# A change to a kernel

A Trainium2 kernel in raw Bass. Each change is traced through the code before it is run; then its result is given, and at the end why.

## The inputs

The reference program's inputs, by name, type and shape:

~~~text
x: float32 [64, 32, 512]
ctx_1024: float32 [64, 257, 512]
mask_Bx1x1xS2_fk0: float32 [64, 1, 1, 257]
L0_xattn_Wq: float32 [512, 512]
L0_xattn_bq: float32 [512]
L0_xattn_Wk: float32 [512, 512]
L0_xattn_bk: float32 [512]
L0_xattn_Wv: float32 [512, 512]
L0_xattn_bv: float32 [512]
L0_xattn_Wo: float32 [512, 512]
L0_xattn_bo: float32 [512]
L0_attn_in_proj_w: float32 [512, 2048]
L0_attn_conv_w: float32 [1024, 1, 4]
L0_attn_conv_b: float32 [1024]
L0_attn_x_proj_w: float32 [1024, 33]
L0_attn_dt_w: float32 [1024]
L0_attn_dt_b: float32 [1024]
L0_attn_A_log: float32 [1024, 16]
L0_attn_D: float32 [1024]
L0_attn_out_proj_w: float32 [1024, 512]
L0_ffn_w1: float32 [2048, 512]
L0_ffn_b1: float32 [2048]
L0_ffn_w2: float32 [512, 2048]
L0_ffn_b2: float32 [512]
~~~

## The kernel

This version passes the check below. Parts that the changes do not touch are left out, as marked.

~~~python
from contextlib import ExitStack
import concourse.bass as bass
import numpy as np
from concourse import mybir
P = 128
ALU = mybir.AluOpType
ACT = mybir.ActivationFunctionType
AX = mybir.AxisListType
F32 = mybir.dt.float32
BF16 = mybir.dt.bfloat16
RMAX = bass.bass_isa.ReduceOp.max
B, S, D = 64, 32, 512
KEYS = 257
H, DEPTH = 16, 32
DI, NS, TAPS = 1024, 16, 4
FF = 2048
DC, IC, FC = D // P, DI // P, FF // P
# ... lines 18 to 28 left out
def wait(engine, semaphore, value):
    if isinstance(value, int) and value <= 0:
        return
    engine.wait_ge(semaphore, value)
def perceiver_kernel(nc, x, ctx_kv, mask, Wq, bq, Wk, bk, Wv, bv, Wo, bo, Win, conv_w, conv_b, Wx,
                     dt_w, dt_b, A_log, Dskip, Wout, w1, b1, w2, b2, ident_f, ident_b, out):
    x_rows = x.rearrange("b s d -> (b s) d")
    out_rows = out.rearrange("b s d -> (b s) d")
    mask_rows = mask.rearrange("b x y k -> (b x y) k")
    bias_dram = nc.dram_tensor("bias_dram", [B, D], F32, kind="Internal").ap()
    bcd_dram = nc.dram_tensor("bcd_dram", [2 * NS + 1, P], F32, kind="Internal").ap()
# ... lines 40 to 44 left out
    with ExitStack() as ctx:
        def sem(name):
            return ctx.enter_context(nc.semaphore(name))
        bank = [ctx.enter_context(nc.psum_tensor(f"bank{i}", [P, 512], F32)) for i in range(8)]
        def keep(name, shape, dt=F32):
            return ctx.enter_context(nc.sbuf_tensor(name, shape, dt))
        idf = keep("idf", [P, P])
# ... lines 52 to 65 left out
        wx_sb = sb("wx_sb", [P, IC, 2 * NS + 1])
# ... lines 67 to 71 left out
        A_sb = sb("A_sb", [P, IC, NS])
# ... lines 73 to 81 left out
        bcd = sb("bcd", [2 * NS + 1, P])
        before_rows = taken[0]
        BC = sb("BC", [P, 2 * NS + 1, P])
# ... lines 85 to 105 left out
        dA = sb("dA", [P, 2, NS * BT, S])
        hb = sb("hb", [P, 2, NS, P])
# ... lines 108 to 170 left out
        k_copied = sem("k_copied")
# ... lines 172 to 193 left out
        ln_rstd = [sem(f"ln_rstd{i}") for i in range(3)]
        ln_done = [sem(f"ln_done{i}") for i in range(3)]
        xn2T_psum = sem("xn2T_psum")
        xn2T_copied = sem("xn2T_copied")
        in_psum = sem("in_psum")
        xpad_ready = sem("xpad_ready")
        xpad_zeroed = sem("xpad_zeroed")
        zs_ready = sem("zs_ready")
        tap_done = sem("tap_done")
        conv_done = sem("conv_done")
        xs_ready = sem("xs_ready")
# ... lines 205 to 211 stand in the diff
        u_ready = sem("u_ready")
        dA_ready = sem("dA_ready")
        scan_step = sem("scan_step")
        hb_added = sem("hb_added")
        sum_step = sem("sum_step")
        xsD_ready = sem("xsD_ready")
        y_step = sem("y_step")
        y_ready = sem("y_ready")
        out_psum = sem("out_psum")
        x2_ready = sem("x2_ready")
        x1_kept = sem("x1_kept")
        x2_stored = sem("x2_stored")
        max_step = sem("max_step")
        xn3T_psum = sem("xn3T_psum")
        xn3T_copied = sem("xn3T_copied")
        xn3_stored = sem("xn3_stored")
        wf_loaded = [sem(f"wf_loaded{i}") for i in range(4)]
        w_max = sem("w_max")
# ... lines 230 to 245 left out
        hq_ready = sem("hq_ready")
        y_psum = sem("y_psum")
        row_step = sem("row_step")
        row_prep = sem("row_prep")
        xb_ready = sem("xb_ready")
        b1_loaded = sem("b1_loaded")
        f_scaled = sem("f_scaled")
        fmax_step = sem("fmax_step")
        o_ready = sem("o_ready")
        x2_loaded = [sem(f"x2_loaded{q}") for q in range(4)]
        out_stored = [sem("out_stored0"), sem("out_stored1")]
# ... lines 257 to 271 stand in the diff
        def schedule(part, engine):
            part.load_context(0)
            part.kv_transpose(0, 0)
            part.load_context(1)
            part.kv_values(0, 0)
            part.kv_values(0, 1)
            part.kv_keys(0, None, None, None, None, False)
            part.keys_copy(0, 0)
# ... lines 280 to 285 stand in the diff
            part.q_spread(0)
            def interval(ta, tm, to, more):
                here, front, back = ta is not None, tm is not None, to is not None
                for b in range(BT):
                    following = here and (b < BT - 1 or more)
                    g = ta * BT + b if here else None
                    keys = DC * (g + 2) if following else 0
                    def place(name):
                        if back:
                            part.decays(to, FINISH_DECAYS.get((b, name), ()))
                            part.scans(to, FINISH.get((b, name), ()))
                        if front:
                            part.decays(tm, BEGIN_DECAYS.get((b, name), ()))
                            part.scans(tm, BEGIN.get((b, name), ()))
                        if not front and not back:
# ... lines 301 to 306 stand in the diff
                    if here:
                        part.scores(g, ta, b, to)
                    if following:
                        part.kv_transpose(g + 1, ta + 2 if b == BT - 1 else 0)
                        if not isinstance(g, int) or g + 2 < B:
# ... lines 312 to 323 stand in the diff
                    place("m")
                    if b == 2 and front:
                        part.rows_load(tm, 0)
                        part.mamba_steps(tm)
                    if b == 2 and here and more:
                        part.ln_q_rows(ta + 1)
                    if b == 3 and back:
                        part.out_rows(to)
                    if b == 3 and here and more:
                        part.q_product(ta + 1)
                        part.q_spread(ta + 1)
                    if following:
                        part.kv_keys(g + 1, b, ta, tm, to, more)
                        part.keys_copy(g + 1, 0)
                    if here:
                        part.normalise(g)
                    if b == 0 and front:
                        part.mamba_rows(tm)
# ... lines 342 to 344 left out
                    if b == 0 and front:
                        part.mamba_transpose(tm, keys)
                    if b == 0 and here:
                        part.transpose_p(g)
                    if b == 0 and front:
                        part.mamba_in(tm, keys)
                    place("t")
                    if b == 0 and front:
                        part.mamba_pad(tm)
                        if not here:
                            part.weights_transpose(0)
                    if b == 2 and front:
                        part.mamba_softplus(tm)
                        part.mamba_gate(tm, keys)
                    place("b")
                    if b > 0 and here:
                        part.transpose_p(g)
                    if b == 0 and front:
                        part.mamba_taps(tm)
                    if b == 1 and front:
                        part.mamba_silu(tm)
                        if not here:
                            part.weights_transpose(1)
                    place("p")
                    if b == 3 and front:
                        part.mamba_skip(tm)
                    if b == 2 and front:
                        part.rows_load(tm, 1)
# ... lines 373 to 378 stand in the diff
                        part.mamba_gated(to)
                    if b == 2 and front:
                        part.mamba_dt(tm)
                    if here:
                        part.weigh_values(g, ta, b)
                    if b == 2 and here and not front:
                        part.bias_table()
                    place("w")
                    if b == 2 and back:
                        part.mamba_out(to)
                    if following:
                        part.kv_values(g + 1, 1)
                    if b == 2 and here and more:
                        part.q_transpose(ta + 1)
                    if b == 2 and front:
                        part.gate_silu(tm)
                    place("d")
                    if b == 1 and front:
                        part.mamba_bcd(tm, keys)
                    if b == 2 and back and not front:
                        part.ffn_prefetch()
                    if b == 2 and back:
                        part.out_sum(to)
                        part.out_norm(to)
                    place("e")
                    if b == 3 and front:
                        part.mamba_keep(tm)
                    if b == 3 and back:
                        part.out_transpose(to, keys)
                    if b == 3 and here:
                        part.wo_product(ta, keys)
# ... lines 410 to 414 left out
            interval(NT - 1, NT - 2, NT - 3, False)
            interval(None, NT - 1, NT - 2, False)
            interval(None, None, NT - 1, False)
        class Part:
            def load_context(self, g): pass
            def weights_prepare(self, b, name): pass
            def weights_load(self): pass
            def weights_transpose(self, i): pass
            def kv_transpose(self, g, rows): pass
            def kv_keys(self, g, b, ta, tm, to, more): pass
            def keys_copy(self, g, j): pass
# ... lines 426 to 431 stand in the diff
            def q_spread(self, t): pass
            def residual(self, t): pass
            def load_bias(self, t): pass
            def bias_table(self): pass
            def scores(self, g, t, b, to): pass
            def softmax(self, g): pass
            def normalise(self, g): pass
            def transpose_p(self, g): pass
            def weigh_values(self, g, t, b): pass
            def wo_product(self, t, keys): pass
            def x1_write(self, t): pass
            def mamba_norm(self, t): pass
            def mamba_rows(self, t): pass
            def mamba_transpose(self, t, keys): pass
            def mamba_in(self, t, keys): pass
            def mamba_pad(self, t): pass
            def mamba_taps(self, t): pass
            def mamba_conv(self, t): pass
            def mamba_silu(self, t): pass
            def mamba_gate(self, t, keys): pass
            def gate_silu(self, t): pass
# ... lines 453 to 458 stand in the diff
            def mamba_skip(self, t): pass
            def decays(self, t, halves): pass
            def scans(self, t, steps): pass
            def mamba_gated(self, t): pass
# ... lines 463 to 469 stand in the diff
            return bass.ds(t * P, P)
        def wT_in(n):
            return bank[2 + n % 4][:, 0:256].bitcast(BF16).rearrange("p (k q) -> p k q", k=4)
        def wT_out(n):
            if n < FC:
                return w1qT[:, :, n * P:(n + 1) * P]
            j, q = (n - FC) // 4, (n - FC) % 4
            return w2qT[:, 4 * q:4 * (q + 1), j * P:(j + 1) * P]
        def weight_piece(w, i):
            if i < 2:
                return w[0][FF // 2 * i:FF // 2 * (i + 1), :].rearrange("(i p) d -> p i d", p=P)
# ... lines 481 to 487 left out
        def tiles(n):
            return min(n, NT) if isinstance(n, int) else n
        def whole(c):
            return c == IC - 1
        def apart(engine):
            engine.sem_inc(passed, 1)
        KV_DMAS, EARLY_DMAS, OTHER_DMAS = 13, 3, 8
        @block.sync
        def _(sp):
            with nc.allow_non_contiguous_dma(reason="small vectors, once"):
                sp.dma_start(idf[:], ident_f).then_inc(kv_loaded, 16)
# ... lines 499 to 508 left out
            class Loads(Part):
                def load_context(self, g):
# ... lines 511 to 514 left out
                    sp.dma_start(maskb[:], mask_rows[g].partition_broadcast(P)).then_inc(mask_loaded, 16)
# ... lines 516 to 520 left out
                def load_bias(self, t):
                    if isinstance(t, int) and t == 0:
                        return
                    if isinstance(t, int) and t == 1:
                        sp.wait_ge(x1_ready, 1)
                    sp.wait_ge(xbo_ready, t)
                    self.bias_rows_load(t)
                def bias_rows_load(self, t):
                    for i in range(BT):
                        row = bias_dram[bass.ds(t * BT + i, 1), :].broadcast_to([S, D])
                        sp.dma_start(bo_sb[i * S:(i + 1) * S, :], row).then_inc(bias_loaded, 16)
                def load_x(self, t):
                    wait(sp, xbo_ready, t)
                    wait(sp, ln_done[0], t)
                    sp.dma_start(x_sb[:], x_rows[tile_rows(t), :]).then_inc(x_loaded, 16)
                    if isinstance(t, int) and t == 0:
                        rest_of_setup()
# ... lines 538 to 550 stand in the diff
                    apart(sp)
                    sp.dma_start(BC[:, NS * i:NS * (i + 1), :], bcd_dram[NS * i:NS * (i + 1)].partition_broadcast(P)
                                 ).then_inc(bc_loaded[i], 16)
                def out_sum(self, t):
                    sp.wait_ge(x2_ready, t + 1)
                    apart(sp)
                    sp.dma_start(x2_dram[tile_rows(t), :], x2[:]).then_inc(x2_stored, 16)
                def out_transpose(self, t, keys):
                    sp.wait_ge(xn3T_copied, t + 1)
                    apart(sp)
                    sp.dma_start(xn3_dram[:, :, tile_rows(t)], xn3T[:]).then_inc(xn3_stored, 16)
# ... lines 562 to 573 left out
                def weights_load(self):
                    sp.wait_ge(wo_psum, NT)
                    sp.wait_ge(x1_ready, NT)
                    for i in range(4):
                        sp.wait_ge(wq_stored[i], 16)
                    sp.dma_start(w1q, w1q_dram.rearrange("(i p) d -> p i d", p=P)).then_inc(wq_loaded[0], 16)
                    sp.dma_start(w2q, w2q_dram.rearrange("(j p) f -> p j f", p=P)).then_inc(wq_loaded[1], 16)
                    with nc.allow_non_contiguous_dma(reason="small vectors, once"):
                        sp.dma_start(fs[:, 0, :], b1.rearrange("(i p) -> p i", p=P)).then_inc(b1_loaded, 16)
                        sp.dma_start(sw2_dram.rearrange("o (j p) -> p (o j)", p=P), fs[:, 3, 0:DC]
                                     ).then_inc(sw2_stored, 16)
# ... lines 585 to 590 left out
            def rest_of_setup():
                sp.dma_start(wstage[1][:, DC * D:].rearrange("p (c n) -> p c n", n=D),
                             Wq.rearrange("(c p) n -> p c n", p=P)).then_inc(early_loaded, 16)
                sp.dma_start(bo_sb[:], bo.partition_broadcast(P)).then_inc(early_loaded, 16)
# ... lines 595 to 615 left out
            sp.dma_start(srow, sw2_dram[0].partition_broadcast(P)).then_inc(sw2_loaded, 16)
            sp.dma_start(brow, b2.partition_broadcast(P)).then_inc(sw2_loaded, 16)
            for q in range(4):
                sp.dma_start(x2r[:, q, :], x2_dram[tile_rows(q), :]).then_inc(x2_loaded[q], 16)
            def store_rows(j, q):
                sp.wait_ge(o_ready, j + 3)
                sp.dma_start(out_rows[tile_rows(j), :], orow[:, q % 2, :]).then_inc(out_stored[q % 2], 16)
# ... lines 623 to 631 left out
        def _(pe):
            pe.wait_ge(kv_loaded, 16 * KV_DMAS)
            pe.wait_ge(last_rows, 16)
            for c in range(DC):
                last = pe.transpose(bank[0][:, c * B:(c + 1) * B], ln_out[0:B, c * P:(c + 1) * P], idf[0:B, 0:B])
# ... lines 637 to 645 left out
            class Products(Part):
                def kv_transpose(self, g, rows):
                    wait(pe, v_copied, 2 * g)
                    wait(pe, xnT_copied, 1 if isinstance(g, int) and g == 1 else rows)
                    pe.wait_ge(ctx_loaded, 16 * (g + 1))
                    for i in range(2):
                        for c in (2 * i, 2 * i + 1):
                            for h in range(2):
                                at = (c % 2) * KF + h * P
                                last = pe.transpose(bank[i][:, at:at + P], ctx_sb[:, h, c * P:(c + 1) * P], idf[:])
                        last.then_inc(ctxT_psum, 1)
                def kv_keys(self, g, b, ta, tm, to, more):
                    wait(pe, k_copied, DC * g)
                    for j in range(2):
                        if b == 0 and j == 0 and to is not None:
                            wait(pe, xn3T_copied, to)
                        if b == 0 and j == 1:
                            wait(pe, x1_ready, ta)
                        if b == 1 and tm is not None:
# ... lines 665 to 670 stand in the diff
                            pe.wait_ge(q_ready, ta + 2)
                        for m in (2 * j, 2 * j + 1):
                            for c in range(DC):
                                if m == 0:
                                    pe.wait_ge(ctxT_copied, DC * g + c + 1)
                                last = pe.matmul(bank[6 + j][:, (m % 2) * KF:(m % 2 + 1) * KF],
                                                 wk_sb[:, c, m * P:(m + 1) * P], ctxT[:, c, :],
                                                 start=(c == 0), stop=(c == DC - 1))
                        last.then_inc(k_psum, 1)
                def kv_values(self, g, h):
                    pe.wait_ge(ctxT_copied, DC * (g + 1))
# ... lines 682 to 685 left out
                def scores(self, g, t, b, to):
                    if b == 0:
                        pe.wait_ge(q_ready, t + 1)
                    pe.wait_ge(k_copied, DC * (g + 1))
                    if isinstance(g, int) and g == 0:
                        pe.wait_ge(kcol_ready, 1)
                    if isinstance(g, int) and g == 3:
                        pe.wait_ge(bias_ready, 1)
                    wait(pe, o_copied, HC * g)
                    if b == 3 and to is not None:
                        pe.wait_ge(x2_ready, to + 1)
                    apart(pe)
# ... lines 698 to 704 left out
                def transpose_p(self, g):
                    for h in range(2):
                        for m in range(DC):
                            pe.wait_ge(p_ready, DC * g + m + 1)
                            last = pe.transpose(bank[2 + h][:, m * P:(m + 1) * P], Pr[:, m, h * P:(h + 1) * P], idf[:])
# ... lines 710 to 725 left out
                def wo_product(self, t, keys):
                    pe.wait_ge(o_copied, HC * BT * (t + 1))
                    wait(pe, k_copied, keys)
# ... lines 729 to 731 left out
                def q_transpose(self, t):
                    pe.wait_ge(ln_done[0], t + 1)
                    pe.wait_ge(v_copied, 1 if isinstance(t, int) and t == 0 else 2 * BT * t - 1)
                    for c in range(DC):
                        last = pe.transpose(bank[0][:, c * P:(c + 1) * P], ln_out[:, c * P:(c + 1) * P], idf[:])
                    last.then_inc(xnT_psum, 1)
                def q_product(self, t):
                    if isinstance(t, int) and t == 0:
                        pe.wait_ge(k_copied, DC)
                        pe.wait_ge(wq_scaled, DC + 1)
                    if not (isinstance(t, int) and t < 2):
# ... lines 743 to 749 left out
                def mamba_transpose(self, t, keys):
                    if isinstance(t, int) and t == 0:
                        pe.wait_ge(w_loaded, 16 * OTHER_DMAS)
                    pe.wait_ge(ln_done[1], t + 1)
                    wait(pe, k_copied, keys - DC // 2)
                    if not (isinstance(t, int) and t < 2):
                        pe.wait_ge(xn3T_copied, t - 1)
                    for c in range(DC):
                        last = pe.transpose(bank[6][:, c * P:(c + 1) * P], ln_out[:, c * P:(c + 1) * P], idf[:])
# ... lines 759 to 764 left out
                                             xn2T[:, c, :], start=(c == 0), stop=(c == DC - 1))
                    last.then_inc(in_psum, 1)
                def mamba_in(self, t, keys):
                    pe.wait_ge(xn2T_copied, t + 1)
                    self.in_product(0)
                    wait(pe, k_copied, keys)
                    wait(pe, x1_ready, t + 1)
                    self.in_product(1)
                def mamba_gate(self, t, keys):
                    wait(pe, k_copied, keys - DC // 2)
                    pe.wait_ge(bcd_copied, t + 1)
# ... lines 776 to 781 stand in the diff
                    wait(pe, k_copied, keys)
                    pe.wait_ge(xpad_ready, 2 * (t + 1))
                    for c in range(IC):
# ... lines 785 to 790 stand in the diff
                        pe.wait_ge(wT_copied, 2 * FC)
                    for c in range(IC):
                        last = pe.matmul(bank[5][:], zs[:, c, :], wout_sb[:, c, :], start=(c == 0), stop=(c == IC - 1))
                    last.then_inc(out_psum, 1)
                def weights_transpose(self, i):
                    pe.wait_ge(wq_loaded[i], 16)
                    if i == 0:
                        pe.wait_ge(x1_ready, NT)
                    for n in range(FC * i, FC * (i + 1)):
                        if n >= 4:
                            pe.wait_ge(wT_copied, n - 3)
# ... lines 802 to 806 left out
                def out_transpose(self, t, keys):
                    pe.wait_ge(ln_done[2], t + 1)
                    wait(pe, k_copied, keys)
                    pe.wait_ge(zs_ready, 2 * NT if isinstance(t, int) and t == NT - 1 else 2 * (t + 2))
                    for c in range(DC):
                        last = pe.transpose(bank[6][:, c * P:(c + 1) * P], ln_out[:, c * P:(c + 1) * P], idf[:])
# ... lines 813 to 832 left out
        def _(act):
            act.wait_ge(kv_loaded, 16 * KV_DMAS)
            for c in range(DC):
                act.copy(grouped(wk_sb, c), ungrouped(0, c)).then_inc(wk_grouped, 1)
            act.wait_ge(setup_pool, 2)
            class Functions(Part):
                def weights_transpose(self, i):
                    act.wait_ge(x1_ready, NT)
                    for n in range(FC * i, FC * (i + 1)):
                        act.wait_ge(wT_psum, n + 1)
                        act.copy(wT_out(n), wT_in(n)).then_inc(wT_copied, 1)
                def kv_transpose(self, g, rows):
                    wait(act, k_psum, 2 * g)
                    wait(act, v_psum, 2 * g)
                    if isinstance(g, int) and g == 0:
# ... lines 848 to 853 left out
                def keys_copy(self, g, j):
                    wait(act, qk_psum, DC * g)
                    act.wait_ge(k_psum, 2 * g + j + 1)
                    for m in (2 * j, 2 * j + 1):
                        act.activation(KT[:, m, 0:KF], bank[6 + j][:, (m % 2) * KF:(m % 2 + 1) * KF],
                                       ACT.Identity, bias=bqkv[:, 1, m:m + 1]).then_inc(k_copied, 1)
                def kv_values(self, g, h):
                    wait(act, o_psum, g)
                    act.wait_ge(v_psum, 2 * g + h + 1)
                    act.copy(V[:, h, :], bank[h][:]).then_inc(v_copied, 1)
                def ln_q(self, t):
                    if isinstance(t, int) and t == 0:
                        act.wait_ge(early_loaded, 16 * EARLY_DMAS)
                        act.activation(A_sb[:], A_sb[:], ACT.Exp).then_inc(setup_act, 1)
                def q_transpose(self, t):
                    act.wait_ge(xnT_psum, t + 1)
                    wait(act, q_psum, t)
                    act.copy(xnT[:].rearrange("p c q -> p (c q)"), bank[0][:]).then_inc(xnT_copied, 1)
# ... lines 872 to 883 left out
                def mamba_rows(self, t):
                    if isinstance(t, int) and t == 0:
# ... lines 886 to 889 left out
                def out_rows(self, t):
                    wait(act, xnT_psum, tiles(t + 4))
                    wait(act, xn2T_psum, tiles(t + 2))
                    wait(act, xn3T_psum, t)
                    self.layernorm_rows(2, t, x2[:])
# ... lines 895 to 905 left out
                def weigh_values(self, g, t, b):
# ... lines 907 to 909 left out
                    for j in range(HC):
                        rows = slice(j * DEPTH, (j + 1) * DEPTH)
                        act.copy(oT[rows, :, b * S:(b + 1) * S],
                                 bank[4][rows, :].rearrange("p (m q) -> p m q", m=DC)[:, :, j * S:(j + 1) * S]
                                 ).then_inc(o_copied, 1)
                def transpose_p(self, g):
                    act.wait_ge(pt_psum, 2 * g + 1)
                    act.copy(PT[:, 0].rearrange("p m q -> p (m q)"), bank[2][:]).then_inc(pt_copied, 1)
                    act.wait_ge(pt_psum, 2 * g + 2)
                    act.copy(PT[:, 1].rearrange("p m q -> p (m q)"), bank[3][:]).then_inc(pt1_copied, 1)
                def mamba_transpose(self, t, keys):
                    if isinstance(t, int) and t == 0:
# ... lines 922 to 924 left out
                    act.copy(xn2T[:].rearrange("p c q -> p (c q)"), bank[6][:]).then_inc(xn2T_copied, 1)
                def mamba_pad(self, t):
                    wait(act, dt_step, 10 * t)
                    for q in range(2):
                        act.wait_ge(in_psum, 4 * t + q + 1)
                        act.copy(xpad[:, 16 * q:16 * (q + 1), TAPS - 1:],
                                 bank[6 + q][:].rearrange("p (e s) -> p e s", s=S)).then_inc(xpad_ready, 1)
                def mamba_taps(self, t):
                    if isinstance(t, int) and t == 0:
                        act.wait_ge(w_quantised, 8)
                    wait(act, u_ready, 2 * t)
                    wait(act, bcd_psum, t)
                    act.wait_ge(xpad_ready, 2 * t + 2)
                    for c in range(IC):
                        act.activation(xs[:, c, :].rearrange("p (b s) -> p b s", s=S),
                                       xpad[:, c * BT:(c + 1) * BT, TAPS - 1:], ACT.Identity,
                                       scale=convw[:, c, TAPS - 1:TAPS], bias=chan[:, 0, c:c + 1]
                                       ).then_inc(tap_done, 1)
                def mamba_silu(self, t):
                    act.wait_ge(conv_done, (TAPS - 1) * IC * (t + 1))
                    act.activation(xs[:], xs[:], ACT.Silu).then_inc(xs_ready, 1)
                    act.preload_act_table_set("natural_log_exp_and_others")
# ... lines 947 to 953 stand in the diff
                        act.wait_ge(in_psum, 4 * t + i + 3)
                        act.activation(zs[:, 4 * i:4 * (i + 1), :].rearrange("p e q -> p (e q)"), bank[6 + i][:],
                                       ACT.Silu).then_inc(zs_ready, 1)
                    act.preload_act_table_set("natural_log_exp_and_others")
                def mamba_softplus(self, t):
                    act.wait_ge(dt_step, 10 * t + 8)
                    act.activation(soft_tmp, dt[:], ACT.Abs).then_inc(dt_act, 1)
                    act.wait_ge(dt_act, 4 * t + 1)
                    act.activation(soft_tmp, soft_tmp, ACT.Exp, scale=-1.0).then_inc(dt_act, 1)
                    act.wait_ge(dt_act, 4 * t + 2)
                    for half in (slice(0, IC // 2), slice(IC // 2, IC)):
# ... lines 965 to 971 left out
                def decays(self, t, halves):
                    first = isinstance(t, int) and t == 0
                    for c, half in halves:
                        if half == 0:
                            act.wait_ge(dt_step, 10 * t + (9 if c < IC // 2 else 10))
# ... lines 977 to 980 left out
                        for n in range(NS // 2 * half, NS // 2 * (half + 1)):
# ... lines 982 to 987 left out
                def out_transpose(self, t, keys):
                    act.wait_ge(xn3T_psum, t + 1)
                    if not (isinstance(t, int) and t == 0):
                        act.wait_ge(xn3_stored, 16 * t)
                    act.copy(xn3T[:].rearrange("p c q -> p (c q)"), bank[6][:]).then_inc(xn3T_copied, 1)
# ... lines 993 to 1010 left out
        def _(pool):
# ... lines 1012 to 1014 left out
            def rstd(i, t):
                pool.wait_ge(ln_stat[i], 2 * (t + 1))
                wait(pool, ln_done[i], t)
                apart(pool)
                pool.tensor_scalar(stats[:, i, 8:9], stats[:, i, 7:8], LN_EPS, None, ALU.add).then_inc(ln_rstd[i], 1)
                pool.wait_ge(ln_rstd[i], 3 * t + 1)
                pool.tensor_tensor(stats[:, i, 9:10], stats[:, i, 8:9], consts[:, 0:1], ALU.pow).then_inc(ln_rstd[i], 1)
                pool.wait_ge(ln_rstd[i], 3 * t + 2)
                apart(pool)
                pool.tensor_scalar(stats[:, i, 10:11], stats[:, i, 6:7], stats[:, i, 9:10], -1.0, ALU.mult, ALU.mult
                                   ).then_inc(ln_rstd[i], 1)
            class Side(Part):
                def kv_keys(self, g, b, ta, tm, to, more):
                    wait(pool, scored, DC * g)
# ... lines 1029 to 1035 stand in the diff
                    wait(pool, x1_ready, t)
                    if isinstance(t, int) and t == 0:
                        pool.tensor_copy(xbo[:], x_sb[:]).then_inc(xbo_ready, 1)
                    else:
                        pool.wait_ge(bias_loaded, 16 * BT * (t + 1))
                        apart(pool)
                        pool.tensor_tensor(xbo[:], x_sb[:], bo_sb[:], ALU.add).then_inc(xbo_ready, 1)
                def mamba_norm(self, t):
                    rstd(1, t)
                def scans(self, t, steps):
                    for k in steps:
                        c, op = CHAIN[k]
                        if op == 2 and not whole(c):
                            pool.wait_ge(scan_step, 4 * IC * t + k + 1)
                            apart(pool)
                            pool.dma_start(hb[:, c % 2, 0:NS // 2, :], hb[:, c % 2, NS // 2:NS, :], accum_op=ALU.add
                                           ).then_inc(hb_added, 16)
                def mamba_pad(self, t):
# ... lines 1054 to 1060 stand in the diff
                    apart(pool)
                    pool.tensor_scalar(xmax[:, 1:2], stats[:, 2, 11:12], stats[:, 2, 9:10], stats[:, 2, 10:11],
                                       ALU.mult, ALU.add).then_inc(max_step, 1)
                def mamba_keep(self, t):
                    if isinstance(t, int) and t == 0:
                        pool.wait_ge(bias_stored, 16)
                    wait(pool, x2_stored, 16 * t)
                    wait(pool, ln_done[2], t)
                    pool.wait_ge(x1_ready, t + 1)
                    apart(pool)
                    pool.tensor_copy(x2[:], x1[:]).then_inc(x1_kept, 1)
# ... lines 1072 to 1082 left out
        def _(dve):
# ... lines 1084 to 1092 left out
            dve.tensor_tensor(last_vT, bank[2][:, 0:DC * B].rearrange("p (m b) -> p m b", b=B),
                              bqkv[:, 2, :].unsqueeze(2).broadcast_to([P, DC, B]), ALU.add).then_inc(last_vT_ready, 1)
            def layernorm_statistics(i, t, rows):
# ... lines 1096 to 1098 left out
                apart(dve)
# ... lines 1100 to 1105 left out
            class Elementwise(Part):
# ... lines 1107 to 1144 left out
                def ln_q(self, t):
                    dve.wait_ge(x_loaded, 16 * (t + 1))
                    layernorm_statistics(0, t, x_sb[:])
                def ln_q_rows(self, t):
                    if isinstance(t, int) and t == 0:
# ... lines 1150 to 1158 left out
                def score_pass(self, g, m):
                    dve.wait_ge(qk_psum, DC * g + m + 1)
                    apart(dve)
                    dve.tensor_tensor_reduce(Pr[:, m, :], bank[2 + m][:, 0:KEYS], maskn[:], 1.0, HIGHEST,
                                             ALU.add, ALU.min, soft[:, 0, m:m + 1]).then_inc(scored, 1)
                def scores(self, g, t, b, to):
                    wait(dve, pt_psum, 2 * g)
                    dve.wait_ge(mask_scaled, g + 1)
                    apart(dve)
# ... lines 1168 to 1172 left out
                def x1_write(self, t):
# ... lines 1174 to 1177 left out
                    if isinstance(t, int) and t == 0:
# ... lines 1179 to 1188 left out
                def mamba_norm(self, t):
                    dve.wait_ge(x1_ready, t + 1)
                    if isinstance(t, int) and t == 0:
                        dve.wait_ge(bias_stored, 16)
                        dve.wait_ge(w_loaded, 16 * OTHER_DMAS)
                    layernorm_statistics(1, t, x1[:])
                def mamba_conv(self, t):
                    dve.wait_ge(xpad_zeroed, t + 1)
                    for half in range(2):
                        for k in range(1, TAPS):
                            for c in range(4 * half, 4 * half + 4):
                                acc = xs[:, c, :].rearrange("p (b s) -> p b s", s=S)
                                src = xpad[:, c * BT:(c + 1) * BT, TAPS - 1 - k:TAPS - 1 - k + S]
                                tap = convw[:, c, TAPS - 1 - k:TAPS - k]
                                if k == 1:
                                    dve.wait_ge(tap_done, IC * t + c + 1)
                                else:
# ... lines 1206 to 1212 stand in the diff
                                          ALU.mult, ALU.add).then_inc(dt_step, 1)
                def mamba_dt(self, t):
                    for i, half in enumerate((slice(0, IC // 2), slice(IC // 2, IC))):
                        dve.wait_ge(dt_act, 4 * t + 3 + i)
                        dve.scalar_tensor_tensor(dt[:, half, :], dt[:, half, :], 0.0, soft_tmp[:, half, :],
                                                 ALU.max, ALU.add).then_inc(dt_step, 1)
                    for i, half in enumerate((slice(0, IC // 2), slice(IC // 2, IC))):
                        dve.wait_ge(dt_step, 10 * t + 9 + i)
                        dve.wait_ge(xs_ready, t + 1)
                        dve.tensor_tensor(u[:, half, :], dt[:, half, :], xs[:, half, :], ALU.mult).then_inc(u_ready, 1)
                def scans(self, t, steps):
                    for k in steps:
                        c, op = CHAIN[k]
                        tile = hb[:, c % 2]
                        flat = tile.rearrange("p n q -> p (n q)")
                        if op == 0:
                            if c == 0:
                                dve.wait_ge(u_ready, 2 * (t + 1))
                                dve.wait_ge(bc_loaded[0], 16 * (t + 1))
                                if isinstance(t, int) and t == 0:
# ... lines 1233 to 1235 left out
                            elif not (isinstance(t, int) and t == 0):
                                dve.wait_ge(scan_step, 4 * IC * (t - 1) + DONE[IC - 2 + c, 3])
                            ins = dve.tensor_tensor(tile, u[:, c, :].unsqueeze(1).broadcast_to([P, NS, P]),
                                                    BC[:, 0:NS, :], ALU.mult)
                        elif op == 1:
                            dve.wait_ge(scan_step, 4 * IC * t + DONE[c, 0])
                            dve.wait_ge(dA_ready, IC * t + c + 1)
                            ins = dve.tensor_tensor_scan(flat, dA[:, c % 2].rearrange("p n s -> p (n s)"), flat, 0.0,
                                                         ALU.mult, ALU.add)
                        elif op == 2:
                            dve.wait_ge(scan_step, 4 * IC * t + DONE[c, 1])
                            if c == 0:
                                dve.wait_ge(bc_loaded[1], 16 * (t + 1))
                            ins = dve.tensor_tensor(tile, tile, BC[:, NS:2 * NS, :], ALU.mult)
                        else:
                            dve.wait_ge(scan_step, 4 * IC * t + DONE[c, 2])
                            if not whole(c):
                                dve.wait_ge(hb_added, 16 * ((IC - 1) * t + c + 1))
                            n = NS // 2 if whole(c) else NS // 4
                            done = (2 * IC + 1) * t + 2 * c
                            while n > 1:
                                dve.tensor_tensor(tile[:, 0:n, :], tile[:, 0:n, :], tile[:, n:2 * n, :], ALU.add
                                                  ).then_inc(sum_step, 1)
                                done += 1
                                dve.wait_ge(sum_step, done)
                                n //= 2
                            ins = dve.tensor_tensor(u[:, c, :], tile[:, 0, :], tile[:, 1, :], ALU.add)
                        ins.then_inc(scan_step, 1)
                def mamba_gated(self, t):
                    dve.wait_ge(scan_step, 4 * IC * (t + 1))
                    dve.wait_ge(xsD_ready, t + 1)
                    dve.tensor_tensor(u[:], u[:], xD[:], ALU.add).then_inc(y_step, 1)
                    dve.wait_ge(y_step, t + 1)
                    dve.wait_ge(zs_ready, 2 * (t + 1))
                    dve.tensor_tensor(zs[:], u[:], zs[:], ALU.mult).then_inc(y_ready, 1)
                def out_sum(self, t):
                    dve.wait_ge(out_psum, t + 1)
                    dve.wait_ge(x1_kept, t + 1)
                    wait(dve, max_step, 2 * t)
                    apart(dve)
                    dve.tensor_tensor_reduce(x2[:], bank[5][:], x2[:], 1.0, LOWEST, ALU.add, ALU.max,
                                             stats[:, 2, 11:12]).then_inc(x2_ready, 1)
# ... lines 1278 to 1284 stand in the diff
            dve.wait_ge(max_step, 2 * NT)
            dve.wait_ge(b1_loaded, 16)
            dve.wait_ge(fpool, 1)
            step(dve.tensor_scalar(fg[:, 1:2], fg[:, 0:1], Q_EPS, 1.0 / 255.0, ALU.max, ALU.mult))
            step(dve.reciprocal(fg[:, 2:3], fg[:, 1:2]))
            step(dve.tensor_scalar(fs[:, 5, :], fs[:, 1, :], fg[:, 1:2], None, ALU.mult))
            step(dve.reciprocal(fs[:, 6, :], fs[:, 5, :]))
            step(dve.tensor_tensor(fs[:, 7, :], fs[:, 0, :], fs[:, 6, :], ALU.mult))
            step(dve.tensor_scalar(fs[:, 7, :], fs[:, 7, :], ROUND, ROUND, ALU.add, ALU.subtract))
            dve.tensor_tensor(fs[:, 7, :], fs[:, 7, :], fs[:, 5, :], ALU.mult).then_inc(f_scaled, 1)
            def quantise_block(i):
# ... lines 1296 to 1374 left out
~~~

## The check

Each version is built for the chip and then run in the instruction-level simulator with its race detector on. The run must end, and the outputs must be finite and agree with the reference within bounds. A version can fail by a data race, a semaphore race, a deadlock, NaN or inf, wrong values, a read of memory that it has not written, or a refusal by the build. The simulator fills memory that was never written with NaN and refuses most reads of bytes that still belong to an earlier tile.

## Change 1, to the kernel above

~~~diff
--- before.py
+++ after.py
@@ -205,7 +205,8 @@
         bcd_psum = sem("bcd_psum")
         bcd_copied = sem("bcd_copied")
         bcd_stored = sem("bcd_stored")
-        dtrow_loaded = sem("dtrow_loaded")
+        dtrow_psum = sem("dtrow_psum")
+        dtrow_copied = sem("dtrow_copied")
         bc_loaded = [sem("b_loaded"), sem("c_loaded")]
         dt_step = sem("dt_step")
         dt_act = sem("dt_act")
@@ -257,15 +258,15 @@
         block = ctx.enter_context(nc.Block())
         CHAIN = [(0, 0), (0, 1), (0, 2)]
         for c in range(1, IC):
-            CHAIN += [(c, 0), (c, 1), (c - 1, 3), (c, 2)]
+            CHAIN += [(c, 0), (c, 1), (c, 2), (c - 1, 3)]
         CHAIN.append((IC - 1, 3))
         DONE = {step: k + 1 for k, step in enumerate(CHAIN)}
-        FINISH = {(0, "a"): range(14, 15), (0, "b"): range(15, 16), (0, "c"): range(16, 20), (0, "e"): range(20, 22),
-                  (1, "a"): range(22, 23), (1, "b"): range(23, 24), (1, "c"): range(24, 26), (1, "d"): range(26, 27),
-                  (2, "a"): range(27, 28), (2, "b"): range(28, 31), (2, "c"): range(31, 32)}
+        FINISH = {(0, "a"): range(13, 14), (0, "b"): range(14, 16), (0, "c"): range(16, 20), (0, "e"): range(20, 21),
+                  (1, "a"): range(21, 22), (1, "b"): range(22, 24), (1, "c"): range(24, 26), (1, "d"): range(26, 28),
+                  (1, "e"): range(28, 29), (2, "a"): range(29, 30), (2, "b"): range(30, 32)}
         BEGIN = {(2, "w"): range(0, 1), (2, "d"): range(1, 2), (2, "e"): range(2, 3), (3, "a"): range(3, 4),
-                 (3, "b"): range(4, 6), (3, "c"): range(6, 8), (3, "d"): range(8, 10), (3, "e"): range(10, 14)}
-        FINISH_DECAYS = {(0, "m"): ((4, 1),), (0, "t"): ((5, 0), (5, 1)), (0, "w"): ((6, 0),), (1, "m"): ((6, 1),),
+                 (3, "b"): range(4, 6), (3, "c"): range(6, 8), (3, "d"): range(8, 10), (3, "e"): range(10, 13)}
+        FINISH_DECAYS = {(0, "a"): ((4, 1),), (0, "t"): ((5, 0), (5, 1)), (0, "w"): ((6, 0),), (1, "m"): ((6, 1),),
                          (1, "w"): ((7, 0),), (1, "d"): ((7, 1),)}
         BEGIN_DECAYS = {(2, "p"): ((0, 0), (0, 1)), (2, "w"): ((1, 0), (1, 1)), (3, "m"): ((2, 0),), (3, "p"): ((2, 1),),
                         (3, "w"): ((3, 0), (3, 1)), (3, "e"): ((4, 0),)}
@@ -280,6 +281,7 @@
             part.keys_copy(0, 1)
             part.load_x(0)
             part.ln_q(0)
+            part.ln_q_rstd(0)
             part.ln_q_rows(0)
             part.q_transpose(0)
             part.q_product(0)
@@ -301,6 +303,7 @@
                             part.weights_prepare(b, name)
                     if b == 0 and front:
                         part.x1_write(tm)
+                        part.mamba_norm(tm)
                     if b == 0 and here:
                         part.load_bias(ta)
                         part.residual(ta)
@@ -312,12 +315,16 @@
                             part.load_context(g + 2)
                     if b == 0 and here and more:
                         part.load_x(ta + 1)
-                    if b == 0 and front:
-                        part.mamba_norm(tm)
-                        if not here:
-                            part.weights_load()
+                    if b == 0 and front and not here:
+                        part.weights_load()
+                    if b == 2 and front:
+                        part.dt_row(tm, keys)
                     if b == 1 and here and more:
                         part.ln_q(ta + 1)
+                    if b == 2 and here and more:
+                        part.ln_q_rstd(ta + 1)
+                    if b == 3 and back:
+                        part.out_rstd(to)
                     place("a")
                     if here:
                         part.softmax(g)
@@ -373,6 +380,8 @@
                     if following:
                         part.kv_values(g + 1, 0)
                     place("c")
+                    if b == 3 and back:
+                        part.out_max(to)
                     if b == 0 and front:
                         part.mamba_conv(tm)
                     if b == 2 and back:
@@ -426,6 +435,7 @@
             def kv_values(self, g, h): pass
             def load_x(self, t): pass
             def ln_q(self, t): pass
+            def ln_q_rstd(self, t): pass
             def ln_q_rows(self, t): pass
             def q_transpose(self, t): pass
             def q_product(self, t): pass
@@ -453,6 +463,7 @@
             def mamba_bcd(self, t, keys): pass
             def rows_load(self, t, i): pass
             def mamba_keep(self, t): pass
+            def dt_row(self, t, keys): pass
             def mamba_steps(self, t): pass
             def mamba_softplus(self, t): pass
             def mamba_dt(self, t): pass
@@ -463,7 +474,9 @@
             def mamba_out(self, t): pass
             def out_sum(self, t): pass
             def out_norm(self, t): pass
+            def out_rstd(self, t): pass
             def out_rows(self, t): pass
+            def out_max(self, t): pass
             def out_transpose(self, t, keys): pass
             def ffn_prefetch(self): pass
         def tile_rows(t):
@@ -538,13 +551,9 @@
                 def mamba_bcd(self, t, keys):
                     for i in range(2):
                         wait(sp, bc_loaded[i], 16 * t)
-                    wait(sp, dtrow_loaded, 16 * t)
                     sp.wait_ge(bcd_copied, t + 1)
                     sp.dma_start(bcd_dram, bcd[:]).then_inc(bcd_stored, 16)
                     sp.wait_ge(bcd_stored, 16 * (t + 1))
-                    apart(sp)
-                    wait(sp, dt_step, 10 * t)
-                    sp.dma_start(BC[:, 2 * NS, :], bcd_dram[2 * NS].partition_broadcast(P)).then_inc(dtrow_loaded, 16)
                 def rows_load(self, t, i):
                     if not (isinstance(t, int) and t == 0):
                         sp.wait_ge(scan_step, 4 * IC * (t - 1) + DONE[IC - 1, 2 * i])
@@ -665,6 +674,8 @@
                             pe.wait_ge(xpad_ready, 2 * tm + j + 1)
                         if b == 2 and j == 0 and tm is not None:
                             pe.wait_ge(bcd_copied, tm + 1)
+                        if b == 2 and j == 1 and tm is not None:
+                            pe.wait_ge(dtrow_copied, tm + 1)
                         if b == 3 and tm is not None:
                             pe.wait_ge(zs_ready, 2 * tm + j + 1)
                         if b == 3 and j == 1 and more:
@@ -776,6 +787,7 @@
                     self.in_product(2)
                     wait(pe, k_copied, keys)
                     pe.wait_ge(xpad_ready, 2 * (t + 1))
+                    pe.wait_ge(dtrow_copied, t + 1)
                     self.in_product(3)
                 def mamba_bcd(self, t, keys):
                     pe.wait_ge(xs_ready, t + 1)
@@ -785,6 +797,11 @@
                         last = pe.matmul(bank[6][0:2 * NS + 1, 0:P], wx_sb[:, c, :], xs[:, c, :],
                                          start=(c == 0), stop=(c == IC - 1))
                     last.then_inc(bcd_psum, 1)
+                def dt_row(self, t, keys):
+                    pe.wait_ge(bcd_copied, t + 1)
+                    wait(pe, k_copied, keys - DC if not isinstance(keys, int) or keys else 0)
+                    pe.matmul(bank[7][:, 0:P], idf[0:2 * NS + 1, 2 * NS:2 * NS + 1].broadcast_to([2 * NS + 1, P]), bcd[:],
+                              start=True, stop=True).then_inc(dtrow_psum, 1)
                 def mamba_out(self, t):
                     pe.wait_ge(y_ready, t + 1)
                     if isinstance(t, int) and t == NT - 2:
@@ -947,7 +964,12 @@
                 def mamba_bcd(self, t, keys):
                     act.wait_ge(bcd_psum, t + 1)
                     wait(act, bcd_stored, 16 * t)
+                    wait(act, dtrow_psum, t)
                     act.copy(bcd[:], bank[6][0:2 * NS + 1, 0:P]).then_inc(bcd_copied, 1)
+                def dt_row(self, t, keys):
+                    act.wait_ge(dtrow_psum, t + 1)
+                    wait(act, dt_step, 10 * t)
+                    act.copy(BC[:, 2 * NS, :], bank[7][:, 0:P]).then_inc(dtrow_copied, 1)
                 def gate_silu(self, t):
                     wait(act, out_psum, t)
                     for i in range(2):
@@ -1029,7 +1051,7 @@
                     pool.wait_ge(mask_loaded, 16 * (g + 1))
                     apart(pool)
                     pool.tensor_scalar(maskn[:], maskb[:], -NEG, 1.0, ALU.mult, ALU.mult).then_inc(mask_scaled, 1)
-                def ln_q(self, t):
+                def ln_q_rstd(self, t):
                     rstd(0, t)
                 def residual(self, t):
                     pool.wait_ge(x_loaded, 16 * (t + 1))
@@ -1054,7 +1076,7 @@
                     wait(pool, dt_step, 10 * t)
                     apart(pool)
                     pool.memset(xpad[:, :, 0:TAPS - 1], 0.0).then_inc(xpad_zeroed, 1)
-                def out_norm(self, t):
+                def out_rstd(self, t):
                     rstd(2, t)
                     pool.wait_ge(ln_rstd[2], 3 * t + 3)
                     wait(pool, max_step, 2 * t)
@@ -1206,7 +1228,7 @@
                                     dve.wait_ge(conv_done, (TAPS - 1) * (IC * t + 4 * half) + 4 * (k - 2) + c % 4 + 1)
                                 dve.scalar_tensor_tensor(acc, src, tap, acc, ALU.mult, ALU.add).then_inc(conv_done, 1)
                 def mamba_steps(self, t):
-                    dve.wait_ge(dtrow_loaded, 16 * (t + 1))
+                    dve.wait_ge(dtrow_copied, t + 1)
                     wait(dve, dA_ready, IC * t)
                     for c in range(IC):
                         dve.tensor_scalar(dt[:, c, :], BC[:, 2 * NS, :], chan[:, 1, c:c + 1], chan[:, 2, c:c + 1],
@@ -1278,7 +1300,7 @@
                 def out_norm(self, t):
                     dve.wait_ge(x2_ready, t + 1)
                     layernorm_statistics(2, t, x2[:])
-                def out_rows(self, t):
+                def out_max(self, t):
                     dve.wait_ge(max_step, 2 * t + 1)
                     dve.tensor_tensor(xmax[:, 0:1], xmax[:, 0:1], xmax[:, 1:2], ALU.max).then_inc(max_step, 1)
             schedule(Elementwise(), dve)
~~~

### Trace

1. Hunks in order.
- Semaphores: `dtrow_loaded` goes; `dtrow_psum` and `dtrow_copied` come.
- `CHAIN` now puts `(c, 2)` before `(c - 1, 3)`. The `FINISH`, `BEGIN` and `FINISH_DECAYS` tables are re-cut. This touches `hb`, `scan_step`, `hb_added` and `sum_step`.
- Schedule: `ln_q_rstd`, `out_rstd`, `out_max` and `dt_row` are placed; `mamba_norm` moves up. `Part` gains stubs.
- SP `mamba_bcd` loses the DMA into `BC[:, 2 * NS, :]` with its waits.
- PE `kv_keys` and `mamba_gate` wait for `dtrow_copied`; PE `dt_row` writes bank 7.
- ACT `mamba_bcd` waits for `dtrow_psum`; ACT `dt_row` copies bank 7 to `BC`.
- Pool `ln_q` becomes `ln_q_rstd`, `out_norm` becomes `out_rstd`; DVE `out_rows` becomes `out_max`; `mamba_steps` waits for `dtrow_copied`.

2. The new chain by hand, IC = 8. (0,0)=0, (0,1)=1, (0,2)=2, then (1,0)=3, (1,1)=4, (1,2)=5, (0,3)=6, then (2,0)=7, (2,1)=8, (2,2)=9, (1,3)=10. A middle group is (4,0)=15 through (3,3)=18. The last is (7,0)=27, (7,1)=28, (7,2)=29, (6,3)=30, (7,3)=31. That is 32 steps. BEGIN covers 0..12 and FINISH covers 13..31 without gap or overlap: 13, 14-15, 16-19, 20, 21, 22-23, 24-25, 26-27, 28, 29, 30-31. `DONE` is computed from `CHAIN`, so its numbers follow.

3. Is the two-slot `hb` still free at each op 0? `(c, 0)` writes slot c % 2, last read by `(c - 2, 3)`. For c = 2 that is index 6 before 7; for c = 7, (5,3)=26 before 27. The DVE order is right. The wait for c ≥ 2 is in or near omitted lines 1233 to 1235; its text cannot be checked. For c = 1, t > 0, `DONE[IC - 2 + c, 3]` names (7,3), the latest step, which is safe.

4. Does the accumulating DMA keep its handshake? Pool runs, for each op 2 with c < 7,
`pool.wait_ge(scan_step, 4 * IC * t + k + 1)` and then a `dma_start(... accum_op=ALU.add).then_inc(hb_added, 16)`. DVE op 3 runs
`dve.wait_ge(hb_added, 16 * ((IC - 1) * t + c + 1))`.
Old order: (0,2)=2, (1,0)=3, (1,1)=4, (0,3)=5, (1,2)=6. Pool's DMA 1 needed `scan_step` 7, which lay past (0,3), and (0,3) had waited for `hb_added` 16. So at most one DMA was in flight on `hb_added`.
New order, t = 0: DMA 0 is issued once `scan_step` reaches 3. DVE goes on with 3, 4 and 5. None of these waits for `hb_added`: op 0 uses slot 1, op 1 waits for `DONE[1, 0]` and `dA_ready`, op 2 waits for `DONE[1, 1]`. `scan_step` reaches 6, and Pool issues DMA 1. Only after (1,2) in its program does DVE reach (0,3), with its wait for `hb_added` ≥ 16.

5. Does anything else hold DMA 1 back until DMA 0 has landed? The only printed wait on `hb_added` is the one in DVE op 3, now later than (1,2). Pool's `scans` prints no wait for it. Pool's instructions between the two wait for `scored` and `mask_loaded`, neither of which follows from DMA 0's completion.
Both DMAs come from the Pool queue. The Trainium skill's DMA page states that the same queue does not order completions, and that each of 16 engines posts its own +1, so two DMAs in flight on one semaphore can fill the count between them. Eight increments of each make 16 while DMA 0 has not wholly landed. DVE then sums `tile[:, 0:n]` over rows that DMA 0 is still writing.

6. Middle and last trips. DMA 4 waits for (4,2)=17, count 18; (3,3)=18 waits for `hb_added` 64 after it, so DMA 3 and DMA 4 can overlap. DMA 6 needs count 26 from (6,2)=25; (5,3)=26 comes later, so DMA 5 can still be in flight. For c = 7, `whole(c)` means no DMA, and (6,3)'s wait counts every DMA issued by then. Six pairs in each tile are therefore exposed, and the ambiguous wait exists in the dependency graph whatever the timing.

7. `dt_row` operands. The stationary is `idf[0:33, 32:33]` broadcast to [33, 128], the moving operand `bcd[:]` [33, 128], the output bank 7 [128, 128] fp32. out[m, q] = Σk idf[k, 32]·bcd[k, q] = bcd[32, q], the dt row on every partition. That lies within one bank with start set. The ACT copy from PSUM to SBUF is legal and writes row 32 of `BC`, which `mamba_steps` reads after `dtrow_copied`.

8. Bank 7 around it. For b = 2 with `following`, keys = DC·(g+2), so the wait is `k_copied` ≥ DC·(g+1), meaning keys g have left bank 7. Afterwards `kv_keys` at b = 2, j = 1 waits for `dtrow_copied` before writing bank 7. Without attention, keys = 0 and the wait drops out; `in_product(1)` was drained by `xpad_ready`, which precedes `xs_ready`, the product and `bcd_copied`. `mamba_gate` waits for `dtrow_copied` before `in_product(3)`. No collision there.

9. `bcd` and `BC` reuse. ACT waits for `bcd_stored` 16t and `dtrow_psum` t before it overwrites `bcd`. Row 32 of `BC` is overwritten after `dt_step` 10t. SP's B and C loads touch rows 0..31 only. The removed SP waits went with the removed DMA.

10. Can the moved LN parts lock up? `out_norm` statistics run on DVE at b = 2 and Pool's `out_rstd` at b = 3 start; ACT `out_rows` follows, and DVE `out_max` comes after "c". `max_step` goes Pool 2t+1, then DVE 2t+2, and `out_sum` waits for 2t. `ln_q` statistics at b = 1 precede `ln_q_rstd` at b = 2, then `ln_q_rows`. `mamba_norm` still follows `x1_write`. No cycle appears.

11. Decays: (4,1) moves to (0,"a"); slot 0 of `dA` was read by (2,1)=8, in BEGIN (3,"d"). (6,0) at (0,"w") follows (4,1)=16 at (0,"c"). (7,0) at (1,"w") follows (5,1)=20 at (0,"e"). These hold in schedule order.

12. Weighing: the PE route for the dt row and the moved norms hold on the printed lines. The chain swap leaves two accumulate DMAs in flight on the single `hb_added`, with the first exposed wait at (0,3) of tile 0. A data race on `hb` is its consequence, but the ambiguous wait is met first. The forecast is a semaphore race report on `hb_added`.

Verdict before the run: it fails with a semaphore race (chance of passing: 9 in 100).

### Result

The version failed with a semaphore race.

~~~text
SemaphoreRace: Pool (I-6072) increments semaphore 179:hb_added from 16 to 32 and is not ordered after DVE (I-6843)'s wait for it >= 16, which can be met by Pool (I-6065) (incremented it to 16) and also by this update: on hardware the wait may pass after either.
~~~

## Trying a fix

Steps 4 and 5 found it: Pool I-6065 is DMA 0 (to 16), I-6072 DMA 1 (to 32), DVE I-6843 the wait of (0,3). DMA 1 must follow DMA 0's increment; a Pool wait supplies that, keeping `CHAIN` and one semaphore.

~~~diff
--- before.py
+++ after.py
@@ -1070,4 +1070,5 @@
                         if op == 2 and not whole(c):
                             pool.wait_ge(scan_step, 4 * IC * t + k + 1)
+                            wait(pool, hb_added, 16 * ((IC - 1) * t + c))
                             apart(pool)
                             pool.dma_start(hb[:, c % 2, 0:NS // 2, :], hb[:, c % 2, NS // 2:NS, :], accum_op=ALU.add
~~~

Each accumulating DMA is now issued only after all earlier ones have completed, so its increment follows those that any earlier DVE wait counts. The counts are 16 times 7t + c, zero only for the first DMA. The awaited DMAs are already issued by Pool and need nothing further from DVE, so no cycle arises. The remaining risk is a second fault in the moved norms, the `dt_row` path or left-out waits on `dA`. Chance of passing: 82 in 100.

The patched version passed the check.

The pass confirms that the added wait in Pool's `scans` removes the report; the patched version was not run on a chip. It cures the fault: DMA 1's increment now follows DMA 0's, and `CHAIN` stays swapped. Given up is any overlap of two accumulating DMAs, and Pool's later work stands behind the wait. One semaphore per `hb` slot, in Pool's increment and DVE's wait and with the counts recut for each slot, is another place to mend.

## Why change 1 failed

In the passing kernel (0,3) was index 5 and (1,2) index 6. DMA 1 therefore needed `scan_step` 7, which lay behind DVE's wait.

The rule is in the message and on the skill's DMA page: two DMAs in flight can fill one count between them. On a chip DVE could sum rows that DMA 0 is still writing, so a chip is exposed too (not run).

The trace in hindsight. The forecast was right. Steps 4 and 5 decided it, and step 6's counts (17, 18, 64, 25, 26, six pairs) recount correctly.

Step 3 leaned on left-out lines for the op 0 wait from c = 2 on and said so. The patched version keeps the PE route for the dt row, the moved norms and the decay tables, so the checks of steps 7 to 11 agree with its pass in the simulator. The data race on `hb` named in step 12 was not reported separately; it is the same fault.

To carry over. When a reorder of a software pipeline moves a consumer's wait behind the step that releases the next DMA, recount which DMAs on that semaphore can be in flight at the wait. Several are safe if the wait counts them all. If one that it does not count can be in flight together with one that it counts, the count no longer says which has landed.
